# A change to a kernel

A Trainium2 kernel in raw Bass for eight cores. Each change is traced through the code before it is run; then its result is given, and at the end why.

## The inputs

From the reference program:

~~~python
kernel_name = 'mk_sandwich_d1_jaxref_1024_69ee8c'
def setup_inputs(seed: int = 0):
    np.random.seed(seed)
    _w = jnp.asarray
    def _L0_attn_setup():
        import jax, jax.numpy as jnp
        import numpy as np
        B, S, D = (1, 4096, 1024)
        H, W = (16, 512)
        HD = D // H
        key = jax.random.key(seed)
        k1, k2, k3 = jax.random.split(key, 3)
        x = jax.random.normal(k1, (B, S, D), dtype=jnp.float32)
        w_qkv = jax.random.normal(k2, (D, 3 * D), dtype=jnp.float32) * 0.02
        w_out = jax.random.normal(k3, (D, D), dtype=jnp.float32) * 0.02
        return {'x': x, 'w_qkv': w_qkv, 'w_out': w_out}
    _L0_attn_in = _L0_attn_setup()
    def _L0_ffn_setup():
        import jax, jax.numpy as jnp
        import numpy as np
        B, S, D = (1, 2048, 1024)
        I = 2048
        E = 8
        K = 2
        LIMIT = 7.0
        ALPHA = 1.702
        EPS = 1e-05
        def _swiglu(h):
            x_glu = jnp.minimum(h[..., ::2], LIMIT)
            x_lin = jnp.clip(h[..., 1::2], -LIMIT, LIMIT)
            return x_glu * jax.nn.sigmoid(ALPHA * x_glu) * (x_lin + 1.0)
        def _moe(t, gate_w, gate_b, mlp1_w, mlp1_b, mlp2_w, mlp2_b):
            T = t.shape[0]
            logits = t @ gate_w + gate_b
            top_v, top_i = jax.lax.top_k(logits, K)
            probs = jax.nn.softmax(top_v, axis=-1)
            w = jnp.zeros((T, E), t.dtype).at[jnp.arange(T)[:, None], top_i].set(probs)
            def body(acc, ew):
                w1, b1, w2, b2, we = ew
                h = _swiglu(t @ w1 + b1)
                y = h @ w2 + b2
                return (acc + we[:, None] * y, None)
            acc0 = jnp.zeros((T, t.shape[1]), t.dtype)
            acc, _ = jax.lax.scan(body, acc0, (mlp1_w, mlp1_b, mlp2_w, mlp2_b, w.T))
            return acc
        key = jax.random.key(seed)
        ks = jax.random.split(key, 4)
        s = 0.02
        return {'x': jax.random.normal(ks[0], (B, S, D), jnp.float32), 'norm_scale': jnp.ones((D,), jnp.float32), 'gate_w': jax.random.normal(ks[1], (D, E), jnp.float32) * s, 'gate_b': jnp.zeros((E,), jnp.float32), 'mlp1_w': jax.random.normal(ks[2], (E, D, 2 * I), jnp.float32) * s, 'mlp1_b': jnp.zeros((E, 2 * I), jnp.float32), 'mlp2_w': jax.random.normal(ks[3], (E, I, D), jnp.float32) * s, 'mlp2_b': jnp.zeros((E, D), jnp.float32)}
    _L0_ffn_in = _L0_ffn_setup()
    _d = {
        "L0_attn_x": _L0_attn_in["x"],
        "L0_attn_w_qkv": _L0_attn_in["w_qkv"],
        "L0_attn_w_out": _L0_attn_in["w_out"],
        "L0_ffn_norm_scale": _L0_ffn_in["norm_scale"],
        "L0_ffn_gate_w": _L0_ffn_in["gate_w"],
        "L0_ffn_gate_b": _L0_ffn_in["gate_b"],
        "L0_ffn_mlp1_w": _L0_ffn_in["mlp1_w"],
        "L0_ffn_mlp1_b": _L0_ffn_in["mlp1_b"],
        "L0_ffn_mlp2_w": _L0_ffn_in["mlp2_w"],
        "L0_ffn_mlp2_b": _L0_ffn_in["mlp2_b"],
    }
    _x0 = _d["L0_attn_x"]
    _d["L0_attn_x"] = jax.random.normal(jax.random.fold_in(jax.random.key(seed), 1), (8, 2048, 1024), dtype=_x0.dtype)
    del _x0
    return _d
~~~

## The kernel

This version passes the check below. Parts that the changes do not touch are left out, as marked.

~~~python
import numpy as np
import concourse.bass as bass
import concourse.mybir as mybir
from concourse.bass_utils import run_bass_kernel_spmd
from concourse.bass import ds
from concourse.alu_op_type import AluOpType as OP
from contextlib import ExitStack
F32 = mybir.dt.float32
BF16 = mybir.dt.bfloat16
I32 = mybir.dt.int32
AF = mybir.ActivationFunctionType
AX = mybir.AxisListType
S, D, H, HD, W = 2048, 1024, 16, 64, 512
C = S // W
NT = S // 128
KC = D // 128
E, IH = 8, 2048
HC = IH // 128
U, NP = 4, 2
UW, DW = KC * 1024, 4 * D
B = 128
NB = 39
# ... lines 23 to 27 left out
EPS, ALPHA, LIMIT, NEG = 1e-5, 1.702, 7.0, -1.0e30
# ... lines 29 to 37 left out
def schedule():
    out = []
    def add(t, *what):
        out.append((t, len(out), what))
# ... lines 42 to 63 left out
    for g in range(C * KC + 2):
        c, p = g // KC, g % KC
        last = g >= C * KC
# ... lines 67 to 72 left out
        if g > 1:
            nu = units(g - 2)
            for n in range(nu):
                t = g + (n + 0.4) / nu
                add(t, "k", g - 2, n)
                add(t + 0.14, "av", g - 2, n)
                if n % (nu // 2) == nu // 2 - 1:
                    add(t + 0.2, "rec", g - 2, 2 * n // nu)
                    add(t + 0.24, "ao", g - 2, 2 * n // nu)
        if last:
            continue
        kinds = []
        outs = c > 0 and 3 <= p < 7
        vi = g + 2
        if outs:
            kinds.append(("o", c - 1, p - 3, 0))
        if g + 1 < C * KC:
            kinds.append(("qp", g + 1))
        if vi < C * KC:
            kinds.append(("v", vi // 8, vi // 4 % 2, vi % 4))
        if g + 1 < C * KC:
            kinds.append(("kp", g + 1))
        if outs:
            kinds.append(("o", c - 1, p - 3, 1))
        t0 = 0.0
        if c + 1 < C and p >= 4:
            norm(g - 2, c + 1, p - 4)
            add(g + 0.01, "t1T", c + 1, p - 4)
            add(g + 0.05, "t1evict", c + 1, p - 4)
            t0 = 0.15
        w = (0.95 - t0) / max(len(kinds), 1)
        for i, kind in enumerate(kinds):
            group(g + t0 + i * w, g + t0 + (i + 1) * w, *kind)
            add(g + t0 + (i + 1) * w, {"qp": "qevict", "kp": "kevict", "v": "vevict", "o": "oevict"}[kind[0]], *kind[1:])
        if outs:
            residual(add, g, c - 1, p - 3)
    for j in range(4):
        t = C * KC + 2.3 + j
        for h in range(2):
            group(t + 0.2 * h, t + 0.2 * h + 0.2, "o", C - 1, j, h)
            add(t + 0.2 * h + 0.22, "oevict", C - 1, j, h)
        residual(add, t - 0.5, C - 1, j)
    return [what for _, _, what in sorted(out)]
def residual(add, t, c, j):
    add(t - 0.3, "xr", c, j)
# ... lines 118 to 124 stand in the diff
    x_d = nc.dram_tensor("x", [S, D], F32, kind="ExternalInput")
    wqkv_d = nc.dram_tensor("wqkv", [D, 3 * D], F32, kind="ExternalInput")
    wout_d = nc.dram_tensor("wout", [D, D], F32, kind="ExternalInput")
    ns_d = nc.dram_tensor("ns", [1, D], F32, kind="ExternalInput")
# ... lines 129 to 132 left out
    wdn_d = nc.dram_tensor("wdn", [E * NP * 128, 2 * DW], F32, kind="ExternalInput")
    b1_d = nc.dram_tensor("b1", [E, U * 1024], F32, kind="ExternalInput")
    b2_d = nc.dram_tensor("b2", [E, D], F32, kind="ExternalInput")
    y_d = nc.dram_tensor("y", [S, D], F32, kind="ExternalOutput")
    wub_d = nc.dram_tensor("wub", [E * NP * 128, UW], BF16)
    wdb_d = nc.dram_tensor("wdb", [E * NP * 128, 2 * DW], BF16)
    t2_d = nc.dram_tensor("t2", [S, D], BF16)
    zt_d = nc.dram_tensor("zt", [S + B, D], F32)
    x1_d = nc.dram_tensor("x1", [S, D], F32)
    es = ExitStack()
    def sb(n, sh, dt):
        return es.enter_context(nc.sbuf_tensor(n, sh, dt))
    def sem(n):
        return es.enter_context(nc.semaphore(n))
    gwt = sb("gwt", [128, KC * E], F32)
    gbt = sb("gbt", [128, E], F32)
    idf = sb("idf", [128, 128], F32)
# ... lines 150 to 155 left out
    cblk = sb("cblk", [128, NB], F32)
    cpj = sb("cpj", [128, NP], F32)
    cpow = sb("cpow", [128, 40], F32)
# ... lines 159 to 164 stand in the diff
    iota_ok, const_ok = sem("iota_ok"), sem("const_ok")
    x1_st, wbf_st = [sem("x10_st"), sem("x11_st")], [sem(f"wbf{i}_st") for i in range(E)]
    lnvar, lninv, t1_ok, t1T_mm, t1f_ok = sem("lnvar"), sem("lninv"), sem("t1_ok"), sem("t1T_mm"), sem("t1f_ok")
    v_mm, v_ok, qp_mm, qp_ok, kp_mm, kp_ok = sem("v_mm"), sem("v_ok"), sem("qp_mm"), sem("qp_ok"), sem("kp_mm"), sem("kp_ok")
    sc_mm, mx_ok, hl_ok, hlT_mm, hlc_ok = sem("sc_mm"), sem("mx_ok"), sem("hl_ok"), sem("hlT_mm"), sem("hlc_ok")
# ... lines 170 to 175 stand in the diff
    def pA(n):
        return esA.enter_context(nc.psum_tensor(n, [128, 512], F32))
# ... lines 178 to 180 left out
    psP = [pA("psP0"), pA("psP1")]
# ... lines 182 to 189 left out
    xln = sA("xln", [128, 4 * D], F32)
    xre = sA("xre", [128, 2 * D], F32)
# ... lines 192 to 199 left out
    tmpa = sA("tmpa", [128, D], F32)
    lst = sA("lst", [128, 16], F32)
    ost = sA("ost", [128, 16], F32)
    lmv = sA("lmv", [128, 16], F32)
# ... lines 204 to 209 stand in the diff
        return psS[:, h * 512:(h + 1) * 512] if j % 2 == 0 else psT[h][:, :]
# ... lines 211 to 216 stand in the diff
                if c > 0:
                    e.wait_ge(t1_ok, 4 * (c - 1) + j + 1)
                e.dma_start(out=xln[:, j * D:(j + 1) * D],
# ... lines 220 to 228 left out
            elif what == "xr":
                c, j = a
# ... lines 231 to 236 stand in the diff
                c, j = a
                tt = 4 * c + j
# ... lines 239 to 244 stand in the diff
        e.iota(irow[:, :], [[1, 128]], channel_multiplier=0,
               allow_small_or_imprecise_dtypes=True).then_inc(iota_ok, 1)
# ... lines 247 to 272 left out
        for i in range(E):
            r0 = i * NP * 128
            e.dma_start(out=wub_d[r0:r0 + NP * 128, :], in_=wua_d[r0:r0 + NP * 128, :],
                        max_dma_last_dim=8192).then_inc(wbf_st[i], 16)
            e.dma_start(out=wdb_d[r0:r0 + NP * 128, :], in_=wdn_d[r0:r0 + NP * 128, :],
                        max_dma_last_dim=8192).then_inc(wbf_st[i], 16)
    def dve_attn(e):
# ... lines 280 to 295 left out
        for what, *a in ORDER:
# ... lines 297 to 337 left out
            elif what == "shift":
# ... lines 339 to 345 left out
                e.scalar_tensor_tensor(hl[:, 8:16], m, -1.0, hl[:, 0:8], OP.mult, OP.subtract).then_inc(hl_ok, 1)
# ... lines 347 to 352 left out
            elif what == "ao":
# ... lines 354 to 359 left out
                e.tensor_tensor(aout[r, s0:s0 + W], psO[hh][r, :], rec[r, :], OP.mult).then_inc(ao_ok, 1)
            elif what == "ostat":
                c, j = a
# ... lines 363 to 370 stand in the diff
                e.tensor_scalar(ost[:, 14:15], ost[:, 13:14], EPS, None, OP.add).then_inc(ovar, 1)
            elif what == "oadd":
                c, j = a
# ... lines 374 to 383 stand in the diff
                c, j = a
                e.wait_ge(lnvar, 4 * c + j + 1)
                e.activation(lmv[:, 4 * j + 3:4 * j + 4], lmv[:, 4 * j + 2:4 * j + 3], AF.Ln)
                e.drain()
                e.activation(lmv[:, 4 * j + 3:4 * j + 4], lmv[:, 4 * j + 3:4 * j + 4], AF.Exp, scale=-0.5).then_inc(lninv, 1)
            elif what == "orstd":
# ... lines 390 to 393 left out
                e.activation(ost[:, 15:16], ost[:, 15:16], AF.Exp, scale=-0.5).then_inc(oinv, 1)
# ... lines 395 to 405 left out
            elif what == "vevict":
# ... lines 407 to 412 left out
                e.copy(dst[:, :, 0:64], src[:, :, 0, :])
                e.copy(dst[:, :, 128:192], src[:, :, 1, :]).then_inc(v_ok, 1)
            elif what == "oevict":
# ... lines 416 to 424 stand in the diff
                hh, kq = key_tile(g, n)
                qs = 0 if kq < 4 else 128 * (kq - 4)
# ... lines 427 to 429 left out
                e.activation(attnT[:, (u % NA) * W + qs:(u % NA + 1) * W], psT[u % 2][:, qs:512], AF.Exp).then_inc(p_ok, 1)
            elif what == "rec":
# ... lines 432 to 439 left out
                e.activation(rec[r, :], rec[r, :], AF.Exp, scale=-1.0).then_inc(rc_ok, 1)
    def pe_attn(e):
        e.wait_ge(const_ok, 1)
        last = {}
        for what, *a in ORDER:
            if what == "t1T":
# ... lines 446 to 448 left out
                if 0 in last:
                    e.wait_ge(*last[0])
                for kc in range(KC):
                    tr = e.transpose(psPb[:, kc * 128:(kc + 1) * 128],
                                     t1tm[:, (j % 2) * D + kc * 128:(j % 2) * D + (kc + 1) * 128], idb[:, :])
                tr.then_inc(t1T_mm, 1)
                last[0] = (t1f_ok, tt + 1)
            elif what in ("qp", "kp"):
                g, kc = a
                c, hp = g // KC, g % KC
                if kc == 0:
                    e.wait_ge(*last[0])
# ... lines 461 to 465 left out
                mm = e.matmul(psP[0][:, :], wqk[:, m:m + 128], t1fm[c % 2][:, kc * W:(kc + 1) * W],
                              start=(kc == 0), stop=(kc == KC - 1))
                if kc == KC - 1:
                    mm.then_inc(qp_mm if what == "qp" else kp_mm, 1)
            elif what == "v":
                c, half, j, kc = a
                if kc == 0:
                    if 1 in last:
                        e.wait_ge(*last[1])
# ... lines 475 to 477 left out
                mm = e.matmul(psP[1][:, :], t1fm[c % 2][:, kc * W + j * 128:kc * W + (j + 1) * 128],
                              wvb[:, kc * D + half * 512:kc * D + (half + 1) * 512],
                              start=(kc == 0), stop=(kc == KC - 1))
                if kc == KC - 1:
                    mm.then_inc(v_mm, 1)
            elif what == "o":
                c, j, h, dk = a
                tt = 4 * c + j
                if dk == 0:
                    e.wait_ge(ao_ok, 2 * KC * (c + 1))
                    e.wait_ge(wo_in, 16)
                    if c < C - 1:
                        e.wait_ge(*last[1])
                    elif j >= 2:
                        e.wait_ge(oe_ok, 2 * (tt - 2) + h + 1)
                    last[1] = (oe_ok, 2 * tt + h + 1)
                s0 = (KC * c + dk) % NO * W
                mm = e.matmul(out_bank(c, j, h), aout[:, s0 + j * 128:s0 + (j + 1) * 128],
                              woutb[:, dk * D + h * 512:dk * D + (h + 1) * 512],
# ... lines 497 to 502 stand in the diff
                hh, qt = n // 4, n % 4
                h0, h1 = ((g - KC) % NKB * 2 + hh) * W, (g % NKB * 2 + hh) * W
                q = qaug[0:64, ((g % NQ) * 2 + hh) * W + qt * 128:((g % NQ) * 2 + hh) * W + (qt + 1) * 128]
# ... lines 506 to 523 left out
            elif what == "k":
# ... lines 525 to 535 left out
                mm = e.matmul(psT[u % 2][:, qs:512], kaug[:, h0:h0 + 128], qaug[:, q0 + qs:q0 + W],
                              start=True, stop=(kq < 4))
                if kq >= 4:
                    mm = e.matmul(psT[u % 2][:, qs:qs + 128], idb[:, :], mkb[:, :], start=False, stop=True)
# ... lines 540 to 564 left out
    def at(n, sh, dt, off):
        return nc.alloc_sbuf_tensor_at(n, sh, dt, offset=off)
    base = nc.lookup_mloc(mark.name).addr + 32
    wupa = [at(f"wupa{u}", [128, UW], BF16, base + u * 2 * UW) for u in range(NP)]
    o = base + NP * 2 * UW
    wdn = [at(f"wdn{j}", [128, 2 * DW], BF16, o + j * 4 * DW) for j in range(NP)]
    dn0 = o
    o += NP * 4 * DW
    wupc = at("wupc", [128, 2 * NP * UW], BF16, o)
    spare = o + NP * 2 * UW
    o += 2 * NP * 2 * UW
    b1bc = [at(f"b1bc{i}", [128, U * 1024], F32, o + i * 4096 * U) for i in range(2)]
    o += 2 * 4096 * U
    b2bc = at("b2bc", [128, D], F32, o)
# ... lines 579 to 588 left out
    ht = [at(f"ht{i}", [128, 512], BF16, o + i * 1024) for i in range(2)]
    o += 2 * 1024
    hf = [at(f"hf{i}", [128, 4 * B], BF16, o + i * 1024) for i in range(2)]
# ... lines 592 to 603 stand in the diff
        [base + i * 4096 for i in range(4)]
    z_at = [base + 16384 + i * 4096 for i in range(4)] + [dn0 + 32768 + i * 4096 for i in range(8)] + \
        [dn0 + i * 4096 for i in range(4)]
    x1b = [at(f"x1b{i}", [128, D], F32, x1_at[i]) for i in range(NT)]
    zin = [at(f"zin{i}", [128, D], F32, z_at[i]) for i in range(NT)]
    def keep(n, w, dt):
        nonlocal o
        t = at(n, [128, w], dt, o)
        o += -(-(4 if dt != BF16 else 2) * w // 32) * 32
# ... lines 613 to 620 stand in the diff
                 ("lst", 6 * NB), ("tokf", NB), ("emp", NB)):
        sm[n] = keep(n, w, F32)
    nk8 = keep("nk8", E * NTH, F32)
# ... lines 624 to 628 left out
    o = scr
    fst, fmv, frr, fmr = keep("fst", NT * 12, F32), keep("fmv", NT * 2, F32), keep("frr", NT, F32), keep("fmr", NT, F32)
# ... lines 631 to 648 stand in the diff
    xT_mm, hT_mm, tev_ok = sem("xT_mm"), sem("hT_mm"), sem("tev_ok")
    up_mm, g_ok, l_ok, su_ok, h_ok, dn_mm, ye_ok, yw_ok = (sem("up_mm"), sem("g_ok"), sem("l_ok"), sem("su_ok"), sem("h_ok"),
                                                          sem("dn_mm"), sem("ye_ok"), sem("yw_ok"))
    zt_st = sem("zt_st")
    x1_in, z_in = [sem(f"x1{i}_in") for i in range(C)], [sem(f"z{i}_in") for i in range(NT)]
    zv_ok, zi_ok, zm_ok, zn_ok, out_ok, out_st = sem("zv_ok"), sem("zi_ok"), sem("zm_ok"), sem("zn_ok"), sem("out_ok"), sem("out_st")
    def b8(t, n=NT):
        return t.unsqueeze(2).broadcast_to([128, n, E])
    def v8(t):
        return t[:, :].rearrange("p (t e) -> p t e", e=E)
    def turn_h(m):
        return m + 1 + min(-(-m // U), NB - 1)
    def turn_x(b):
        return 0 if b == 0 else turn_h(U * (b - 1)) + 1
# ... lines 663 to 677 stand in the diff
            elif tt == 8:
                e.wait_ge(l_ok, (NB - 1) * U)
            elif tt == 12:
                e.wait_ge(up_mm, (NB - 1) * U + 1)
            e.dma_start(out=x1b[tt][:, :], in_=x1_d[tt * 128:(tt + 1) * 128, :]).then_inc(x1_in[tt // 4], 16)
        e.wait_ge(zt_st, 16 * NB)
        for tt in range(NT):
            e.dma_start(out=zin[tt][:, :], in_=zt_d[tt * 128:(tt + 1) * 128, :]).then_inc(z_in[tt], 16)
        for tt in range(NT):
# ... lines 687 to 689 left out
    def pool_moe(e):
# ... lines 691 to 697 left out
        def add_rows(b):
# ... lines 699 to 701 left out
            e.indirect_dma_start(out=zt_d[:, :], out_offset=bass.IndirectOffsetOnAxis(ap=sidx[:, b:b + 1], axis=0),
                                 in_=ysb[:, :], in_offset=None, compute_op=OP.add).then_inc(zt_st, 16)
        def stage(t, j):
# ... lines 705 to 725 stand in the diff
        e.wait_ge(nxt_ok, 1)
        for j in range(NP):
            stage(0, j)
        for b in range(NB):
            nb = b + 1
            if 1 <= nb < E:
                e.wait_ge(wbf_st[nb], 32)
# ... lines 733 to 735 left out
            if nb < NB:
                if b >= 1:
                    e.wait_ge(l_ok, b * U)
                fetch(b1bc[nb % 2][:, :], b1_d, b1i[:, nb:nb + 1], b_most, b1_in[nb % 2])
                e.wait_ge(up_mm, b * U + 1)
                fetch(wupa[0][:, :], wub_d, dni[:, NP * nb:NP * nb + 1], w_most, up_in[0])
            if b >= 1:
                e.wait_ge(dn_mm, b * U)
                fetch(wdn[1][:, :], wdb_d, dni[:, NP * b + 1:NP * b + 2], w_most, dn_in[1])
            if nb < NB:
                e.wait_ge(up_mm, b * U + 2)
# ... lines 747 to 751 left out
            if nb < NB:
                e.wait_ge(dn_mm, b * U + 2)
# ... lines 754 to 759 left out
        for tt in range(NT):
            e.wait_ge(x1_in[tt // 4], 64)
# ... lines 762 to 778 stand in the diff
            e.matmul(psV[1][:, s * E:NT * E], onesb[:, :], mb[:, 0:(NT - s) * E], start=False, stop=(s == NT - 1))
        for tt in range(NT):
            mm = e.matmul(psY[:, 0:E], onesb[:, :], mb[:, tt * E:(tt + 1) * E], start=(tt == 0), stop=(tt == NT - 1))
        mm.then_inc(rank_mm, 1)
        e.wait_ge(oh_ok, 1)
        for i in range(2 * NT):
            mm = e.matmul(psY[:, 512:512 + 6 * NB], ohr[:, i * 128:(i + 1) * 128], rhs[:, i * 6 * NB:(i + 1) * 6 * NB],
                          start=(i == 0), stop=(i == 2 * NT - 1))
        mm.then_inc(lst_mm, 1)
        pe_xT(e, 0)
        for n in range(NU + 2):
# ... lines 790 to 793 left out
            if 1 <= n <= NU:
# ... lines 795 to 807 stand in the diff
        if k >= 2:
            e.wait_ge(tev_ok, k - 1)
        else:
            e.wait_ge(idx_ok, 1)
        for kc in range(KC):
            tr = e.transpose(psV[k % 2][:, :].bitcast(BF16)[:, kc * 128:(kc + 1) * 128],
                             xtm[b % 2][:, kc * 128:(kc + 1) * 128], idb[:, :])
        tr.then_inc(xT_mm, 1)
    def pe_up(e, n):
# ... lines 817 to 819 left out
        if u < NP:
            e.wait_ge(up_in[u], 16 * (b + 1))
        elif b == 0:
            e.wait_ge(up_in[u], 16)
# ... lines 824 to 829 left out
        for g in range(2):
            for kc in range(KC):
                mm = e.matmul(psU[n % 2][:, g * 512:(g + 1) * 512], xfm[b % 2][:, kc * B:(kc + 1) * B],
                              w[:, w0 + kc * 1024 + g * 512:w0 + kc * 1024 + (g + 1) * 512], start=(kc == 0), stop=(kc == KC - 1))
        mm.then_inc(up_mm, 1)
    def pe_hT(e, m):
# ... lines 836 to 839 left out
        for c in range(4):
            tr = e.transpose(psV[k % 2][:, :].bitcast(BF16)[:, c * 128:(c + 1) * 128], ht[m % 2][:, c * 128:(c + 1) * 128], idb[:, :])
        tr.then_inc(hT_mm, 1)
    def pe_down(e, m):
        b, u = divmod(m, U)
        e.wait_ge(tev_ok, turn_h(m) + 1)
        e.wait_ge(dn_in[u // 2], 16 * (b + 1))
        if u == 0 and b >= 1:
            e.wait_ge(ye_ok, b)
        for c in range(4):
            for t in range(2):
                mm = e.matmul(psY[:, t * 512:(t + 1) * 512], hf[m % 2][:, c * B:(c + 1) * B],
                              wdn[u // 2][:, u % 2 * DW + c * D + t * 512:u % 2 * DW + c * D + (t + 1) * 512],
# ... lines 853 to 882 stand in the diff
            if n < NU:
                e.wait_ge(g_ok, n + 1)
                e.activation(gt[n % 2][:, :], gt[n % 2][:, :], AF.Silu, scale=ALPHA).then_inc(su_ok, 1)
            if n >= 1:
# ... lines 887 to 890 left out
                e.copy(hf[m % 2][:, :], psV[turn_h(m) % 2][:, :].bitcast(BF16)[:, 0:512]).then_inc(tev_ok, 1)
# ... lines 892 to 896 left out
        for tt in range(NT):
# ... lines 898 to 900 left out
            e.activation(frr[:, tt:tt + 1], frr[:, tt:tt + 1], AF.Exp, scale=-0.5).then_inc(zi_ok, 1)
# ... lines 902 to 904 left out
    def act_norm(e, tt):
        e.wait_ge(zm_ok, tt + 1)
        e.activation(zin[tt][:, :], zin[tt][:, :], AF.Identity, scale=frr[:, tt:tt + 1],
                     bias=fmr[:, tt:tt + 1]).then_inc(zn_ok, 1)
    def act_weigh(e, b):
        e.wait_ge(ye_ok, b + 1)
        e.activation(ysb[:, :], ysb[:, :], AF.Copy, scale=wsl[:, b:b + 1]).then_inc(yw_ok, 1)
    def act_xfm(e, b):
        e.wait_ge(xT_mm, b + 1)
# ... lines 914 to 956 stand in the diff
        e.tensor_reduce(s["mx"], lg, AX.X, OP.max)
        e.drain()
        e.tensor_tensor(ky, lg, b8(s["mx"]), OP.is_ge)
# ... lines 960 to 962 left out
        e.tensor_reduce(s["kx"], ky, AX.X, OP.max)
        e.drain()
        e.tensor_tensor(oh1, ky, b8(s["kx"]), OP.is_equal)
        e.drain()
        e.scalar_tensor_tensor(s["lg"], s["oh1"], NEG, s["lg"], OP.mult, OP.add)
# ... lines 968 to 970 left out
        e.tensor_tensor(s["dd"], s["mx2"], s["mx"], OP.subtract).then_inc(gd_ok, 1)
# ... lines 972 to 975 left out
        e.tensor_reduce(s["kx2"], ky2, AX.X, OP.max)
        e.drain()
# ... lines 978 to 984 stand in the diff
        e.reciprocal(p1, s["dd"])
# ... lines 986 to 997 left out
        e.wait_ge(rank_mm, 1)
# ... lines 999 to 1015 left out
        e.tensor_tensor(s["oh1"], s["oh1"], s["pp"], OP.mult)
        e.tensor_tensor(s["oh2"], s["oh2"], s["pp"], OP.mult)
        e.drain()
        e.tensor_reduce(s["pf"][:, 0:NT], oh1, AX.X, OP.add)
# ... lines 1020 to 1026 stand in the diff
        e.drain()
        e.tensor_copy(s["bf"], blki[:, :])
# ... lines 1029 to 1042 left out
        e.drain().then_inc(oh_ok, 1)
# ... lines 1044 to 1148 left out
        for tt in range(NT):
# ... lines 1150 to 1190 left out
def _host_layout(L0_attn_x, L0_attn_w_qkv, L0_attn_w_out, L0_ffn_norm_scale,
# ... lines 1192 to 1200 left out
    def bias(a):
        return a.reshape(E, U, 512)
    wup = np.stack([cols(w1[:, :, 0::2]), cols(w1[:, :, 1::2])], axis=4).reshape(E, U, 128, UW)
    wdn = w2.reshape(E, U, 4, 128, D).transpose(0, 1, 3, 2, 4).reshape(E, NP, 2, 128, DW).transpose(0, 1, 3, 2, 4).reshape(E * NP * 128, 2 * DW)
# ... lines 1205 to 1226 left out
~~~

## The check

Each version is built for the chip and then run in the instruction-level simulator with its race detector on. The run must end, and the outputs must be finite and agree with the reference within bounds. A version can fail by a data race, a semaphore race, a deadlock, NaN or inf, wrong values, a read of memory that it has not written, or a refusal by the build. The simulator fills memory that was never written with NaN and refuses most reads of bytes that still belong to an earlier tile.

## Change 1, to the kernel above

~~~diff
--- before.py
+++ after.py
@@ -118,7 +118,21 @@
     add(t + 1.02, "ostat", c, j)
     add(t + 1.1, "orstd", c, j)
     add(t + 1.2, "oadd", c, j)
-    add(t + 1.6, "x1s", c, j)
+    add(t + 1.25, "x1s", c, j)
+    add(t + 1.26, "xstat", c, j)
+    add(t + 1.32, "xrstd", c, j)
+    add(t + 1.40, "xscale", c, j)
+    add(t + 1.46, "xsinv", c, j)
+    add(t + 1.48, "xn", c, j)
+    add(t + 1.5, "xns", c, j)
+    add(t + 1.54, "xq", c, j)
+    add(t + 1.6, "t2", c, j)
+    add(t + 1.62, "t2s", c, j)
+    for h in range(2):
+        add(t + 1.64 + 0.3 * h, "qT", c, j, h)
+        add(t + 1.70 + 0.3 * h, "qTe", c, j, h)
+        add(t + 1.78 + 0.3 * h, "gate", c, j, h)
+        add(t + 1.86 + 0.3 * h, "ge", c, j, h)
 ORDER = schedule()
 def build_nc():
     nc = bass.Bass("TRN2", target_bir_lowering=False, detect_race_conditions=False)
@@ -159,6 +173,8 @@
     ctt = sb("ctt", [128, 2 * NT], F32)
     irow = sb("irow", [128, 128], F32)
     icol = sb("icol", [128, 1], F32)
+    lgr = sb("lgr", [128, NT * E], F32)
+    xss = sb("xss", [128, NT], F32)
     mark = sb("mark", [128, 8], F32)
     par_in, xl_in, xr_in = sem("par_in"), [sem(f"xl{i}_in") for i in range(4)], [sem("xr0_in"), sem("xr1_in")]
     wv_in, wqk_in, wo_in = [sem("wv0_in"), sem("wv1_in")], [sem("wqk0_in"), sem("wqk1_in")], sem("wo_in")
@@ -170,6 +186,9 @@
     shr_in = [sem("shr0_in"), sem("shr1_in")]
     k_mm, p_ok, av_mm, rc_ok, ao_ok = sem("k_mm"), sem("p_ok"), sem("av_mm"), sem("rc_ok"), sem("ao_ok")
     o_mm, oe_ok, ovar, oinv, x1_ok = sem("o_mm"), sem("oe_ok"), sem("ovar"), sem("oinv"), sem("x1_ok")
+    ns_in, xvar, xri_ok, xv2_ok, xsi_ok, xss_ok = sem("ns_in"), sem("xvar"), sem("xri_ok"), sem("xv2_ok"), sem("xsi_ok"), sem("xss_ok")
+    xn_ok, xn_st, q_ok, t2_ok, t2_st = sem("xn_ok"), sem("xn_st"), sem("q_ok"), sem("t2_ok"), sem("t2_st")
+    qT_mm, qTe_ok, g_mm, ge_ok = sem("qT_mm"), sem("qTe_ok"), sem("g_mm"), sem("ge_ok")
     esA = ExitStack()
     def sA(n, sh, dt):
         return esA.enter_context(nc.sbuf_tensor(n, sh, dt))
@@ -204,6 +223,14 @@
     mxv = sA("mxv", [128, 16], F32)
     hl = sA("hl", [128, 16], BF16)
     srow = [sA(f"srow{i}", [16, 128], BF16) for i in range(2)]
+    nsb = sA("nsb", [128, D], F32)
+    qb = sA("qb", [128, D], F32)
+    qT = sA("qT", [128, D // 2], F32)
+    t2r = sA("t2r", [128, D], BF16)
+    xst = sA("xst", [128, 16], F32)
+    xsc = sA("xsc", [128, 8], F32)
+    def otmp(c, j):
+        return tmpa[:, :] if c < C - 1 else xln[:, j * D:(j + 1) * D]
     def out_bank(c, j, h):
         if c < C - 1:
             return psP[1][:, :]
@@ -211,6 +238,7 @@
     def sp_attn(e):
         e.dma_start(out=gwt[:, :], in_=gw_d[:, :]).then_inc(par_in, 16)
         e.dma_start(out=gbt[:, :], in_=gb_d[:, :]).then_inc(par_in, 16)
+        e.dma_start(out=nsb[:, :], in_=ns_d[0:1, :].broadcast_to([128, D])).then_inc(ns_in, 16)
         for what, *a in ORDER:
             if what == "xl":
                 c, j = a
@@ -231,6 +259,8 @@
                 tt = 4 * c + j
                 if tt >= 2:
                     e.wait_ge(x1_st[j % 2], 16 * (tt // 2))
+                    e.wait_ge(xn_ok, tt - 1)
+                    e.wait_ge(q_ok, tt - 1)
                 e.dma_start(out=xre[:, (j % 2) * D:(j % 2 + 1) * D],
                             in_=x_d[tt * 128:(tt + 1) * 128, :]).then_inc(xr_in[j % 2], 16)
             elif what == "x1s":
@@ -239,6 +269,16 @@
                 e.wait_ge(x1_ok, tt + 1)
                 e.dma_start(out=x1_d[tt * 128:(tt + 1) * 128, :],
                             in_=xre[:, (j % 2) * D:(j % 2 + 1) * D]).then_inc(x1_st[j % 2], 16)
+            elif what == "xns":
+                c, j = a
+                tt = 4 * c + j
+                e.wait_ge(xn_ok, tt + 1)
+                e.dma_start(out=zt_d[tt * 128:(tt + 1) * 128, :], in_=otmp(c, j)).then_inc(xn_st, 16)
+            elif what == "t2s":
+                c, j = a
+                tt = 4 * c + j
+                e.wait_ge(t2_ok, tt + 1)
+                e.dma_start(out=t2_d[tt * 128:(tt + 1) * 128, :], in_=t2r[:, :]).then_inc(t2_st, 16)
     def pool_attn(e):
         e.iota(icol[:, :], [[0, 1]], channel_multiplier=1,
                allow_small_or_imprecise_dtypes=True).then_inc(iota_ok, 1)
@@ -363,8 +403,9 @@
                 tt = 4 * c + j
                 e.wait_ge(oe_ok, 2 * tt + 2)
                 e.drain()
-                e.bn_stats(ost[:, 0:6], tmpa[:, 0:512])
-                e.bn_stats(ost[:, 6:12], tmpa[:, 512:1024])
+                o = otmp(c, j)
+                e.bn_stats(ost[:, 0:6], o[:, 0:512])
+                e.bn_stats(ost[:, 6:12], o[:, 512:1024])
                 e.drain()
                 e.bn_aggr(ost[:, 12:14], ost[:, 0:12])
                 e.drain()
@@ -374,10 +415,54 @@
                 tt = 4 * c + j
                 x = xre[:, (j % 2) * D:(j % 2 + 1) * D]
                 e.wait_ge(oinv, tt + 1)
-                e.tensor_scalar(tmpa[:, :], tmpa[:, :], ost[:, 12:13], ost[:, 15:16], OP.subtract, OP.mult)
+                o = otmp(c, j)
+                e.tensor_scalar(o, o, ost[:, 12:13], ost[:, 15:16], OP.subtract, OP.mult)
                 e.wait_ge(xr_in[j % 2], 16 * (tt // 2 + 1))
                 e.drain()
-                e.tensor_tensor(x, x, tmpa[:, :], OP.add).then_inc(x1_ok, 1)
+                e.tensor_tensor(x, x, o, OP.add).then_inc(x1_ok, 1)
+            elif what == "xstat":
+                c, j = a
+                x = xre[:, (j % 2) * D:(j % 2 + 1) * D]
+                if 4 * c + j >= 1:
+                    e.wait_ge(xn_ok, 4 * c + j)
+                e.drain()
+                e.bn_stats(xst[:, 0:6], x[:, 0:512])
+                e.bn_stats(xst[:, 6:12], x[:, 512:1024])
+                e.drain()
+                e.bn_aggr(xst[:, 12:14], xst[:, 0:12])
+                e.drain()
+                e.tensor_scalar(xsc[:, 0:1], xst[:, 13:14], EPS, None, OP.add).then_inc(xvar, 1)
+            elif what == "xscale":
+                c, j = a
+                tt = 4 * c + j
+                e.wait_ge(xri_ok, tt + 1)
+                e.scalar_tensor_tensor(xsc[:, 2:3], xst[:, 12:13], -1.0, xsc[:, 1:2], OP.mult, OP.mult)
+                e.tensor_tensor(xsc[:, 3:4], xst[:, 13:14], xsc[:, 1:2], OP.mult)
+                e.drain()
+                e.tensor_tensor(xsc[:, 3:4], xsc[:, 3:4], xsc[:, 1:2], OP.mult)
+                e.drain()
+                e.tensor_scalar(xsc[:, 3:4], xsc[:, 3:4], EPS, None, OP.add).then_inc(xv2_ok, 1)
+            elif what == "xq":
+                c, j = a
+                tt = 4 * c + j
+                e.wait_ge(xsi_ok, tt + 1)
+                e.tensor_tensor(xss[:, tt:tt + 1], xsc[:, 4:5], xsc[:, 1:2], OP.mult).then_inc(xss_ok, 1)
+                if tt == 0:
+                    e.wait_ge(ns_in, 16)
+                if tt >= 1:
+                    e.wait_ge(qT_mm, 2 * tt)
+                    e.wait_ge(t2_ok, tt)
+                e.scalar_tensor_tensor(qb[:, :], xre[:, (j % 2) * D:(j % 2 + 1) * D], xst[:, 12:13], nsb[:, :],
+                                       OP.subtract, OP.mult).then_inc(q_ok, 1)
+            elif what == "ge":
+                c, j, h = a
+                tt = 4 * c + j
+                e.wait_ge(g_mm, 2 * tt + h + 1)
+                if h == 0:
+                    e.tensor_copy(lgr[:, tt * E:(tt + 1) * E], psP[1][:, 0:E]).then_inc(ge_ok, 1)
+                else:
+                    e.drain()
+                    e.tensor_tensor(lgr[:, tt * E:(tt + 1) * E], lgr[:, tt * E:(tt + 1) * E], psP[1][:, 0:E], OP.add).then_inc(ge_ok, 1)
     def act_attn(e):
         for what, *a in ORDER:
             if what == "lnrstd":
@@ -416,9 +501,41 @@
                 c, j, h = a
                 tt = 4 * c + j
                 e.wait_ge(o_mm, 2 * tt + h + 1)
-                if h == 0 and tt >= 1:
-                    e.wait_ge(x1_ok, tt)
-                e.copy(tmpa[:, h * 512:(h + 1) * 512], out_bank(c, j, h)).then_inc(oe_ok, 1)
+                if h == 0 and 1 <= tt and c < C - 1:
+                    e.wait_ge(xn_st, 16 * tt)
+                e.copy(otmp(c, j)[:, h * 512:(h + 1) * 512], out_bank(c, j, h)).then_inc(oe_ok, 1)
+            elif what == "xrstd":
+                c, j = a
+                tt = 4 * c + j
+                e.wait_ge(xvar, tt + 1)
+                e.activation(xsc[:, 1:2], xsc[:, 0:1], AF.Ln)
+                e.drain()
+                e.activation(xsc[:, 1:2], xsc[:, 1:2], AF.Exp, scale=-0.5).then_inc(xri_ok, 1)
+            elif what == "xsinv":
+                c, j = a
+                tt = 4 * c + j
+                e.wait_ge(xv2_ok, tt + 1)
+                e.activation(xsc[:, 4:5], xsc[:, 3:4], AF.Ln)
+                e.drain()
+                e.activation(xsc[:, 4:5], xsc[:, 4:5], AF.Exp, scale=-0.5).then_inc(xsi_ok, 1)
+            elif what == "xn":
+                c, j = a
+                e.activation(otmp(c, j), xre[:, (j % 2) * D:(j % 2 + 1) * D], AF.Identity, scale=xsc[:, 1:2],
+                             bias=xsc[:, 2:3]).then_inc(xn_ok, 1)
+            elif what == "t2":
+                c, j = a
+                tt = 4 * c + j
+                e.wait_ge(q_ok, tt + 1)
+                if tt >= 1:
+                    e.wait_ge(t2_st, 16 * tt)
+                e.activation(t2r[:, :], qb[:, :], AF.Copy, scale=xss[:, tt:tt + 1]).then_inc(t2_ok, 1)
+            elif what == "qTe":
+                c, j, h = a
+                tt = 4 * c + j
+                e.wait_ge(qT_mm, 2 * tt + h + 1)
+                if 2 * tt + h >= 1:
+                    e.wait_ge(g_mm, 2 * tt + h)
+                e.copy(qT[:, :], psP[1][:, :]).then_inc(qTe_ok, 1)
             elif what == "k":
                 g, n = a
                 u = KCUM[g] + n
@@ -497,6 +614,26 @@
                               start=(dk == 0), stop=(dk == KC - 1))
                 if dk == KC - 1:
                     mm.then_inc(o_mm, 1)
+            elif what == "qT":
+                c, j, h = a
+                tt = 4 * c + j
+                e.wait_ge(*last[1])
+                e.wait_ge(q_ok, tt + 1)
+                for kc in range(4):
+                    tr = e.transpose(psP[1][:, kc * 128:(kc + 1) * 128], qb[:, h * 512 + kc * 128:h * 512 + (kc + 1) * 128], idf[:, :])
+                tr.then_inc(qT_mm, 1)
+                last[1] = (qTe_ok, 2 * tt + h + 1)
+            elif what == "gate":
+                c, j, h = a
+                tt = 4 * c + j
+                e.wait_ge(qTe_ok, 2 * tt + h + 1)
+                if tt == 0 and h == 0:
+                    e.wait_ge(par_in, 32)
+                for kc in range(4):
+                    mm = e.matmul(psP[1][:, 0:E], qT[:, kc * 128:(kc + 1) * 128], gwt[:, (4 * h + kc) * E:(4 * h + kc + 1) * E],
+                                  start=(kc == 0), stop=(kc == 3))
+                mm.then_inc(g_mm, 1)
+                last[1] = (ge_ok, 2 * tt + h + 1)
             elif what == "q":
                 g, n = a
                 c, hp = g // KC, g % KC
@@ -592,12 +729,6 @@
     o += 2 * 1024
     ysb = at("ysb", [128, D], F32, o)
     o += 4096
-    xres = at("xres", [128, NT * D], F32, spare)
-    qb = [at(f"qb{i}", [128, D], F32, dn0 + i * 4096) for i in range(2)]
-    qT = [at(f"qT{i}", [128, D], F32, dn0 + 8192 + i * 4096) for i in range(2)]
-    nsb = at("nsb", [128, D], F32, dn0 + 16384)
-    t2r = [at(f"t2r{i}", [128, D], BF16, dn0 + 20480 + i * 2048) for i in range(2)]
-    xnr = [at(f"xnr{i}", [128, D], F32, dn0 + 24576 + i * 4096) for i in range(2)]
     ohr = at("ohr", [128, 2 * NT * 128], BF16, spare)
     rhs = at("rhs", [128, 2 * NT * 6 * NB], BF16, spare + 8192)
     x1_at = [spare + i * 4096 for i in range(8)] + [spare + 32768 + 16384 + i * 4096 for i in range(4)] + \
@@ -613,8 +744,7 @@
         return t
     o, scr, scr_end = scr, o, o
     sm = {}
-    for n, w in (("st6", NT * 12), ("mv", NT * 2), ("va", NT), ("rr", NT), ("vr", NT), ("ss", NT),
-                 ("lg", NT * E), ("oh1", NT * E), ("oh2", NT * E), ("ky", NT * E), ("ky2", NT * E), ("mx", NT), ("kx", NT),
+    for n, w in (("lg", NT * E), ("oh1", NT * E), ("oh2", NT * E), ("ky", NT * E), ("ky2", NT * E), ("mx", NT), ("kx", NT),
                  ("mx2", NT), ("kx2", NT), ("dd", NT), ("pp", NT * E), ("sk2", NB), ("chg", 40), ("cvs", NB * NP), ("pf", 2 * NT), ("bf", 2 * NT), ("rf", 2 * NT), ("ne", E),
                  ("nkm", E * E), ("nbk", E), ("incl", E), ("bas", E), ("tot", 1), ("bm", NB), ("bc8", NB * E), ("pq", NB * E),
                  ("ebf", NB), ("skp", NB), ("wr", NB), ("nb", NB), ("kk", NB), ("msk", 40), ("m2", 2), ("b2f", NB), ("wrem", 2 * NT), ("wgt", 2 * NT),
@@ -631,18 +761,12 @@
     o = scr_end
     dni, sti, mski, b1i, b2i = keep("dni", NB * NP, I32), keep("sti", NB * NP, I32), keep("mski", 2, I32), keep("b1i", NB, I32), keep("b2i", NB, I32)
     gidx, sidx, wsl = keep("gidx", NB, I32), keep("sidx", NB, I32), keep("wsl", NB, F32)
-    xmv, xrr, xmr = keep("xmv", 2 * NT, F32), keep("xrr", NT, F32), keep("xmr", NT, F32)
     assert o <= SB_END
     psU = [esB.enter_context(nc.psum_tensor(f"psU{i}", [128, 1024], F32)) for i in range(2)]
     psV = [esB.enter_context(nc.psum_tensor(f"psV{i}", [128, 512], F32)) for i in range(2)]
     psY = esB.enter_context(nc.psum_tensor("psY", [128, 1024], F32))
-    ns_in, xst_ok, xri_ok, xv2_ok, xsi_ok = sem("ns_in"), sem("xst_ok"), sem("xri_ok"), sem("xv2_ok"), sem("xsi_ok")
-    xs_ok, q_ok, t2_ok, xn_ok, qT_mm, qTa_ok, qTb_ok, g_mm = (sem("xs_ok"), sem("q_ok"), sem("t2_ok"), sem("xn_ok"), sem("qT_mm"),
-                                                             sem("qTa_ok"), sem("qTb_ok"), sem("g_mm"))
-    gd_ok, ge_ok, mb_ok, rank_mm, oh_ok, lst_mm, idx_ok = (sem("gd_ok"), sem("ge_ok"), sem("mb_ok"), sem("rank_mm"), sem("oh_ok"),
+    gd_ok, gx_ok, mb_ok, rank_mm, oh_ok, lst_mm, idx_ok = (sem("gd_ok"), sem("gx_ok"), sem("mb_ok"), sem("rank_mm"), sem("oh_ok"),
                                                           sem("lst_mm"), sem("idx_ok"))
-    t2_st, xn_st = [sem("t20_st"), sem("t21_st")], [sem("xn0_st"), sem("xn1_st")]
-    x1r_in = [sem(f"x1r{i}_in") for i in range(C)]
     b1_in, b2_in = [sem("b10_in"), sem("b11_in")], sem("b2_in")
     up_in, st_in, cp_ok, dn_in, nxt_ok = [sem(f"up{u}_in") for u in range(U)], [sem(f"st{j}_in") for j in range(NP)], sem("cp_ok"), [sem(f"dn{j}_in") for j in range(NP)], sem("nxt_ok")
     xtm_in = [sem(f"xtm{i}_in") for i in range(2)]
@@ -663,15 +787,6 @@
     def sp_moe(e):
         for i in range(2):
             e.wait_ge(x1_st[i], 8 * NT)
-        for cc in range(C):
-            e.dma_start(out=xres[:, cc * 4 * D:(cc + 1) * 4 * D].rearrange("p (t d) -> p t d", d=D),
-                        in_=x1_d[cc * W:(cc + 1) * W, :].rearrange("(t p) d -> p t d", p=128)).then_inc(x1r_in[cc], 16)
-        e.dma_start(out=nsb[:, :], in_=ns_d[0:1, :].broadcast_to([128, D])).then_inc(ns_in, 16)
-        for tt in range(NT):
-            e.wait_ge(t2_ok, tt + 1)
-            e.dma_start(out=t2_d[tt * 128:(tt + 1) * 128, :], in_=t2r[tt % 2][:, :]).then_inc(t2_st[tt % 2], 16)
-            e.wait_ge(xn_ok, tt + 1)
-            e.dma_start(out=zt_d[tt * 128:(tt + 1) * 128, :], in_=xnr[tt % 2][:, :]).then_inc(xn_st[tt % 2], 16)
         for tt in range(NT):
             if tt == 0:
                 e.wait_ge(cp_ok, NP * (NB - 1))
@@ -705,21 +820,18 @@
             fetch(wupc[:, (NP + j) * UW:(NP + j + 1) * UW], wuc_d, sti[:, NP * t + j:NP * t + j + 1], w_most, st_in[j])
         for i in range(2):
             e.wait_ge(x1_st[i], 8 * NT)
+        e.wait_ge(xn_st, 16 * NT)
+        e.wait_ge(t2_st, 16 * NT)
+        e.wait_ge(wbf_st[0], 32)
+        for u in range(NP):
+            e.dma_start(out=wupa[u][:, :], in_=wub_d[u * 128:(u + 1) * 128, :]).then_inc(up_in[u], 16)
+        e.dma_start(out=b1bc[0][:, :], in_=b1_d[0:1, :].broadcast_to([128, U * 1024])).then_inc(b1_in[0], 16)
+        e.dma_start(out=b2bc[:, :], in_=b2_d[0:1, :].broadcast_to([128, D])).then_inc(b2_in, 16)
+        for j in range(NP):
+            e.dma_start(out=wdn[j][:, :], in_=wdb_d[j * 128:(j + 1) * 128, :]).then_inc(dn_in[j], 16)
         for j in range(NP):
             e.dma_start(out=wupc[:, j * UW:(j + 1) * UW], in_=wuc_d[j * 128:(j + 1) * 128, :],
                         max_dma_last_dim=8192).then_inc(up_in[NP + j], 16)
-        e.wait_ge(wbf_st[0], 32)
-        for u in range(NP):
-            e.dma_start(out=wupa[u][:, :], in_=wub_d[u * 128:(u + 1) * 128, :]).then_inc(up_in[u], 16)
-        e.wait_ge(g_mm, NT)
-        for i in range(2):
-            e.wait_ge(t2_st[i], 8 * NT)
-            e.wait_ge(xn_st[i], 8 * NT)
-        for j in range(NP):
-            e.dma_start(out=wdn[j][:, :], in_=wdb_d[j * 128:(j + 1) * 128, :]).then_inc(dn_in[j], 16)
-        e.wait_ge(xn_ok, NT)
-        e.dma_start(out=b1bc[0][:, :], in_=b1_d[0:1, :].broadcast_to([128, U * 1024])).then_inc(b1_in[0], 16)
-        e.dma_start(out=b2bc[:, :], in_=b2_d[0:1, :].broadcast_to([128, D])).then_inc(b2_in, 16)
         e.wait_ge(idx_ok, 1)
         tokens(0)
         tokens(1)
@@ -762,17 +874,6 @@
             e.wait_ge(zn_ok, tt + 1)
             e.tensor_tensor(x1b[tt][:, :], x1b[tt][:, :], zin[tt][:, :], OP.add).then_inc(out_ok, 1)
     def pe_moe(e):
-        for tt in range(NT):
-            e.wait_ge(q_ok, tt + 1)
-            if tt >= 2:
-                e.wait_ge(qTa_ok, tt - 1)
-                e.wait_ge(qTb_ok, tt - 1)
-            for kc in range(KC):
-                tr = e.transpose(psU[tt % 2][:, kc * 128:(kc + 1) * 128], qb[tt % 2][:, kc * 128:(kc + 1) * 128], idf[:, :])
-            tr.then_inc(qT_mm, 1)
-            if tt >= 1:
-                pe_gate(e, tt - 1)
-        pe_gate(e, NT - 1)
         e.wait_ge(mb_ok, 1)
         e.matmul(psV[1][:, 0:NT * E], ust[:, :], mb[:, :], start=True, stop=False)
         for s in range(1, NT):
@@ -795,13 +896,6 @@
                 pe_hT(e, n - 1)
             if n % U == 1 and n // U + 1 < NB:
                 pe_xT(e, n // U + 1)
-    def pe_gate(e, tt):
-        e.wait_ge(qTa_ok, tt + 1)
-        e.wait_ge(qTb_ok, tt + 1)
-        for kc in range(KC):
-            mm = e.matmul(psV[0][:, tt * E:(tt + 1) * E], qT[tt % 2][:, kc * 128:(kc + 1) * 128],
-                          gwt[:, kc * E:(kc + 1) * E], start=(kc == 0), stop=(kc == KC - 1))
-        mm.then_inc(g_mm, 1)
     def pe_xT(e, b):
         k = turn_x(b)
         e.wait_ge(xtm_in[b % 2], 16 * (b // 2 + 1))
@@ -853,30 +947,8 @@
                               start=(u == 0 and c == 0), stop=(u == U - 1 and c == 3))
         mm.then_inc(dn_mm, 1)
     def act_moe(e):
-        e.wait_ge(xst_ok, 1)
-        e.activation(sm["rr"][:, :], sm["va"][:, :], AF.Ln)
-        e.drain()
-        e.activation(xrr[:, :], sm["rr"][:, :], AF.Exp, scale=-0.5).then_inc(xri_ok, 1)
-        e.wait_ge(xv2_ok, 1)
-        e.activation(sm["vr"][:, :], sm["vr"][:, :], AF.Ln)
-        e.drain()
-        e.activation(sm["vr"][:, :], sm["vr"][:, :], AF.Exp, scale=-0.5).then_inc(xsi_ok, 1)
-        e.wait_ge(xs_ok, 1)
-        for tt in range(NT):
-            e.wait_ge(q_ok, tt + 1)
-            if tt >= 2:
-                e.wait_ge(t2_st[tt % 2], 16 * (tt // 2))
-            e.activation(t2r[tt % 2][:, :], qb[tt % 2][:, :], AF.Copy, scale=sm["ss"][:, tt:tt + 1]).then_inc(t2_ok, 1)
-            e.wait_ge(qT_mm, tt + 1)
-            if tt >= 2:
-                e.wait_ge(g_mm, tt - 1)
-            e.copy(qT[tt % 2][:, 512:1024], psU[tt % 2][:, 512:1024]).then_inc(qTb_ok, 1)
-            if tt >= 2:
-                e.wait_ge(xn_st[tt % 2], 16 * (tt // 2))
-            e.activation(xnr[tt % 2][:, :], xres[:, tt * D:(tt + 1) * D], AF.Identity, scale=xrr[:, tt:tt + 1],
-                         bias=xmr[:, tt:tt + 1]).then_inc(xn_ok, 1)
         e.wait_ge(gd_ok, 1)
-        e.activation(sm["dd"][:, :], sm["dd"][:, :], AF.Exp).then_inc(ge_ok, 1)
+        e.activation(sm["dd"][:, :], sm["dd"][:, :], AF.Exp).then_inc(gx_ok, 1)
         act_xfm(e, 0)
         for n in range(NU + 1):
             b, u = divmod(n, U)
@@ -914,43 +986,9 @@
         e.copy(xfm[b % 2][:, :], psV[turn_x(b) % 2][:, :].bitcast(BF16)).then_inc(tev_ok, 1)
     def dve_moe(e):
         s = {n: t[:, :] for n, t in sm.items()}
-        for tt in range(NT):
-            if tt % 4 == 0:
-                e.wait_ge(x1r_in[tt // 4], 16)
-            e.bn_stats(sm["st6"][:, 12 * tt:12 * tt + 6], xres[:, tt * D:tt * D + 512])
-            e.bn_stats(sm["st6"][:, 12 * tt + 6:12 * tt + 12], xres[:, tt * D + 512:(tt + 1) * D])
-        e.drain()
-        for tt in range(NT):
-            e.bn_aggr(xmv[:, 2 * tt:2 * tt + 2], sm["st6"][:, 12 * tt:12 * tt + 12])
-        e.drain()
-        mean, var = [xmv[:, :].rearrange("p (t s) -> p t s", s=2)[:, :, i] for i in range(2)]
-        e.tensor_scalar(s["va"], var, EPS, None, OP.add).then_inc(xst_ok, 1)
-        e.wait_ge(xri_ok, 1)
-        e.tensor_tensor(s["vr"], var, xrr[:, :], OP.mult)
-        e.scalar_tensor_tensor(xmr[:, :], mean, -1.0, xrr[:, :], OP.mult, OP.mult)
-        e.drain()
-        e.tensor_tensor(s["vr"], s["vr"], xrr[:, :], OP.mult)
-        e.drain()
-        e.tensor_scalar(s["vr"], s["vr"], EPS, None, OP.add).then_inc(xv2_ok, 1)
-        e.wait_ge(xsi_ok, 1)
-        e.tensor_tensor(s["ss"], s["vr"], xrr[:, :], OP.mult).then_inc(xs_ok, 1)
-        e.wait_ge(ns_in, 16)
-        for tt in range(NT + 1):
-            if tt < NT:
-                if tt >= 2:
-                    e.wait_ge(qT_mm, tt - 1)
-                    e.wait_ge(t2_ok, tt - 1)
-                e.scalar_tensor_tensor(qb[tt % 2][:, :], xres[:, tt * D:(tt + 1) * D], xmv[:, 2 * tt:2 * tt + 1],
-                                       nsb[:, :], OP.subtract, OP.mult).then_inc(q_ok, 1)
-            if tt >= 1:
-                e.wait_ge(qT_mm, tt)
-                if tt >= 3:
-                    e.wait_ge(g_mm, tt - 2)
-                e.tensor_copy(qT[(tt - 1) % 2][:, 0:512], psU[(tt - 1) % 2][:, 0:512]).then_inc(qTa_ok, 1)
-        e.wait_ge(g_mm, NT)
         lg, oh1, oh2, ky, ky2 = v8(sm["lg"]), v8(sm["oh1"]), v8(sm["oh2"]), v8(sm["ky"]), v8(sm["ky2"])
         desc = cdesc[:, :].unsqueeze(1).broadcast_to([128, NT, E])
-        e.tensor_tensor(lg, v8(psV[0][:, 0:NT * E]), b8(s["ss"]), OP.mult)
+        e.tensor_tensor(lg, v8(lgr), b8(xss[:, :]), OP.mult)
         e.drain()
         e.tensor_tensor(lg, lg, gbt[:, :].unsqueeze(1).broadcast_to([128, NT, E]), OP.add)
         e.drain()
@@ -978,7 +1016,7 @@
         e.tensor_tensor(oh2, ky2, b8(s["kx2"]), OP.is_equal)
         e.drain()
         e.tensor_tensor(mb[:, :], s["oh1"], s["oh2"], OP.add).then_inc(mb_ok, 1)
-        e.wait_ge(ge_ok, 1)
+        e.wait_ge(gx_ok, 1)
         p1, p2 = s["wgt"][:, 0:NT], s["wgt"][:, NT:2 * NT]
         e.tensor_scalar(s["dd"], s["dd"], 1.0, None, OP.add)
         e.drain()
@@ -1020,7 +1058,6 @@
         e.tensor_reduce(s["pf"][:, NT:2 * NT], oh2, AX.X, OP.add)
         e.drain()
         e.tensor_copy(posi[:, :], s["pf"])
-        e.wait_ge(xn_ok, NT)
         e.drain()
         e.tensor_scalar(blki[:, :], posi[:, :], 7, None, OP.arith_shift_right)
         e.tensor_scalar(rowi[:, :], posi[:, :], 127, None, OP.bitwise_and)
~~~

### Trace

1. Hunks in order.
 - `residual` gains x1s at t+1.25, then xstat, xrstd, xscale, xsinv, xn, xns, xq, t2, t2s, and per half qT, qTe, gate, ge.
 - New `lgr`, `xss` and sems are allocated. `nsb`, `qb`, `qT`, `t2r` move into the attention scope, `xst`, `xsc` are new there, and `otmp` picks `tmpa` (c<3) or an `xln` slot (c=3).
 - SP loads `nsb`. xr adds waits on `xn_ok` and `q_ok`, and xns/t2s stores are added.
 - DVE uses `otmp` and adds xstat, xscale, xq, ge.
 - ACT oevict waits `xn_st` instead of `x1_ok`, and xrstd, xsinv, xn, t2, qTe are added.
 - PE adds qT and gate on `psP[1]` with `last[1]`.
 - The MoE side loses its second norm and gate pass, `ge_ok` there becomes `gx_ok`, and pool prefetches are reordered.

2. Scalars of one tile. DVE xstat writes `xsc[:,0:1]` and raises `xvar`. ACT xrstd waits `e.wait_ge(xvar, tt + 1)`, then has Ln, drain, Exp and `xri_ok`. DVE xscale waits `xri_ok`, and its write of `xsc[:,2:3]` precedes a drain and `xv2_ok`. ACT xsinv waits `xv2_ok`. Does xn, which has no wait of its own, read `xsc[:,1:2]` or `xsc[:,2:3]` early? ACT has already passed `e.wait_ge(xv2_ok, tt + 1)` at +1.46, before xn at +1.48, and that covers both writes.

3. Reuse of `xsc` and `xst` by the next tile. xstat waits `e.wait_ge(xn_ok, 4 * c + j)`, so the previous xn has read its scalars. xq of the previous tile is earlier on DVE, and `e.drain()` follows before the overwrite. That reuse is ordered.

4. Reuse of `tmpa`. The new wait in oevict is `if h == 0 and 1 <= tt and c < C - 1: e.wait_ge(xn_st, 16 * tt)`. Only SP's xns raises `xn_st`, after `e.wait_ge(xn_ok, tt + 1)`. `xn_ok` is raised only by ACT's xn. The wait therefore protects the store's bytes, but it makes ACT depend on an ACT instruction of the previous tile. The question is whether that xn lies earlier in `ORDER`.

5. Times for tiles 0 and 1 (c=0, j=0 and 1). Tile 0 comes from g=11: c=1, p=3, `residual(add, 11, 0, 0)`. Its entries are ostat 12.02, orstd 12.10, oadd 12.20, x1s 12.25, xstat 12.26, xrstd 12.32, xscale 12.40, xsinv 12.46, xn 12.48, xns 12.50.
 Tile 1 comes from g=12: c=1, p=4. `outs` is true and c+1=2 < 4, so t0=0.15. The kinds are o half 0, qp, v (vi=14 < 32), kp and o half 1, five in all, so w=(0.95-0.15)/5=0.16. The entry `add(g + t0 + (i + 1) * w, ...)` with i=0 places oevict(0,1,0) at 12.31.

6. ACT's stream, as `act_attn` walks `ORDER` in sorted order: orstd(tile 0) at 12.10, oevict(0,1,0) at 12.31, xrstd(tile 0) at 12.32, xsinv at 12.46, xn at 12.48. At 12.31 tt=1, h=0, c=0 < 3, so ACT waits `xn_st` >= 16. At that moment `xn_st` is 0. The first 16 come from xns(tile 0), which needs `xn_ok` >= 1, which needs ACT's instruction at 12.48. ACT's queue is strict FIFO by the Trainium skill's PSUM page, so 12.48 cannot pass the wait at 12.31.

7. Could another increment of `xn_st` release it? The printed changes hold one `then_inc(xn_st, 16)`, in SP's xns. The semaphore is new in this diff, so left-out unchanged lines cannot raise it. The old wait was `x1_ok` >= 1, raised by DVE's oadd at 12.20 after orstd at 12.10, both before 12.31. That explains why the former form advanced: the release point moved from 12.20 to after 12.50.

8. A middle and a last case. Tile 6 (g=21, p=5, c=2) has the same w, so oevict h=0 is at 21.31 and tile 5's xn at 20+1.48=21.48: same cycle. Tile 4 (g=19, p=3) has its evict at 19.19 against tile 3's xn at 14+1.48=15.48, so that one would pass. Tile 11 (g=30, p=6, c=3): c+1<C is false, t0=0; vi=32 gives no v; kinds are o, qp, kp, o, w=0.2375, evict at 30.2375 against tile 10's xn at 30.48, a cycle again. Tiles 12 to 15 skip the wait. The first to bite is tile 1.

9. `psP[1]` on PE. Tile 3's qT h=0 is at 14+1.64=15.64. At g=15 (p=7) the kinds are qp, v, kp, with w=0.8/3, so v runs 15.417 to 15.683. The spread inside `group` is left out; if it is even, qT falls before the last v matmul. In the tail, o(3,1,0) spans 35.3 to 35.5 and tile 12's qT is at 35.44. `last[1] = (oe_ok, 2 * tt + h + 1)` was set at dk=0, so qT would wait for the evict of an unfinished group. This would be a second cycle, subject to unseen lines, and comes later than step 6.

10. The gate's operands: fp32 transposes of `qb` into fp32 `psP[1]`, ACT copying to `qT`, DVE reading one PSUM input in ge. `e.wait_ge(*last[1])` and `e.wait_ge(qTe_ok, ...)` order the bank's writes and reads. Within ge, h=1 adds to `lgr` after `e.drain()`. These are legal and ordered.

11. `xln` for c=3: tile 12 writes slot 0 from ACT after t1evict of chunk 3. The printed transpose `t1T` feeds `t1T_mm`, but the t1 write and its `t1_ok` wait are on lines left out. No further `xl` load targets those slots.

12. MoE removals. `xn_st` and `t2_st` are awaited at 16*NT in pool before the first prefetch, replacing the per-parity waits. The old `ge_ok` handshake is renamed to `gx_ok` on both ACT and DVE. `lg` now reads `lgr` and `xss`, both written by DVE itself. These sections are never reached if step 6 holds.

13. Weighing: the cycle of step 6 rests wholly on printed lines and on no timing. ACT stops at oevict(0,1,0), SP stops at xns(tile 0), DVE stops at xscale(tile 0) waiting `xri_ok`, and PE stops soon after, at o half 1 of tile 1 or before. The possible cycles of step 9 come later. The forecast is a deadlock in the attention phase, at the second token tile.

Verdict before the run: it deadlocks (chance of passing: 2 in 100).

### Result

The version deadlocked.

~~~text
DeadlockException: Deadlock detected!
simulate(): machine quiescent with 5 timeline(s) still parked — deadlock:
  Core 0: ACT waits for SP, SP waits for ACT.
  Core 0: ACT is stuck at I-2834 (EventSemaphore, just before kernel.py:506): xn_st (Sem159) is 0 and must be >= 16. SP I-116 (DMACopy, kernel.py:276) would add 16, but comes 1 instruction after I-115, where SP is stuck; 15 more instructions would add to it.
  Core 0: SP is stuck at I-115 (EventSemaphore, just before kernel.py:276): xn_ok (Sem158) is 0 and must be >= 1. ACT I-2861 (Activation, kernel.py:523) would add 1, but comes 27 instructions after I-2834, where ACT is stuck; 15 more instructions would add to it.
  Core 0: DVE is stuck at I-964 (EventSemaphore, just before kernel.py:439): xri_ok (Sem154) is 0 and must be >= 1. ACT I-2839 (Activation, kernel.py:513) would add 1, but comes 5 instructions after I-2834, where ACT is stuck; 15 more instructions would add to it.
  Core 0: PL is stuck at I-9847 (EventSemaphore, just after kernel.py:317): barrier_Pool_Activation_PE_DVE_SP_gather (Sem96) is 0 and must be >= 4. ACT I-9839 (EventSemaphore, just after kernel.py:538) would add 1, but comes 1853 instructions after I-2834, where ACT is stuck; 7 more instructions would add to it.
  Core 0: PE is stuck at I-6169 (EventSemaphore, just before kernel.py:673): p_ok (Sem143) is 101 and must be >= 102. ACT I-2842 (Activation, kernel.py:547) would add 1, but comes 8 instructions after I-2834, where ACT is stuck; 346 more instructions would add to it.
~~~

## Trying a fix

Step 6 found it: ACT I-2834 is `oevict` of tile 1, awaiting `xn_st` 16; SP I-115 awaits `xn_ok` from ACT I-2861, tile 0's `xn`. A repair must put `xn` before the next eviction in `ORDER`, and, for step 9, the gate chain outside `psP[1]` groups.

~~~diff
--- before.py
+++ after.py
@@ -85,13 +85,14 @@
         outs = c > 0 and 3 <= p < 7
         vi = g + 2
-        if outs:
-            kinds.append(("o", c - 1, p - 3, 0))
+        if outs and vi < C * KC:
+            kinds.append(("v", vi // 8, vi // 4 % 2, vi % 4))
         if g + 1 < C * KC:
             kinds.append(("qp", g + 1))
-        if vi < C * KC:
+        if not outs and vi < C * KC:
             kinds.append(("v", vi // 8, vi // 4 % 2, vi % 4))
         if g + 1 < C * KC:
             kinds.append(("kp", g + 1))
         if outs:
+            kinds.append(("o", c - 1, p - 3, 0))
             kinds.append(("o", c - 1, p - 3, 1))
         t0 = 0.0
@@ -119,19 +120,19 @@
     add(t + 1.1, "orstd", c, j)
     add(t + 1.2, "oadd", c, j)
-    add(t + 1.25, "x1s", c, j)
-    add(t + 1.26, "xstat", c, j)
-    add(t + 1.32, "xrstd", c, j)
-    add(t + 1.40, "xscale", c, j)
-    add(t + 1.46, "xsinv", c, j)
-    add(t + 1.48, "xn", c, j)
-    add(t + 1.5, "xns", c, j)
-    add(t + 1.54, "xq", c, j)
-    add(t + 1.6, "t2", c, j)
-    add(t + 1.62, "t2s", c, j)
+    add(t + 1.21, "x1s", c, j)
+    add(t + 1.22, "xstat", c, j)
+    add(t + 1.23, "xrstd", c, j)
+    add(t + 1.24, "xscale", c, j)
+    add(t + 1.25, "xsinv", c, j)
+    add(t + 1.26, "xn", c, j)
+    add(t + 1.27, "xns", c, j)
+    add(t + 1.28, "xq", c, j)
+    add(t + 1.29, "t2", c, j)
+    add(t + 1.30, "t2s", c, j)
     for h in range(2):
-        add(t + 1.64 + 0.3 * h, "qT", c, j, h)
-        add(t + 1.70 + 0.3 * h, "qTe", c, j, h)
-        add(t + 1.78 + 0.3 * h, "gate", c, j, h)
-        add(t + 1.86 + 0.3 * h, "ge", c, j, h)
+        add(t + 1.32 + 0.045 * h, "qT", c, j, h)
+        add(t + 1.33 + 0.045 * h, "qTe", c, j, h)
+        add(t + 1.34 + 0.045 * h, "gate", c, j, h)
+        add(t + 1.35 + 0.045 * h, "ge", c, j, h)
 ORDER = schedule()
 def build_nc():
~~~

Each `xn` now stands at t+1.26, while the next tile's first eviction comes at t+1.71 or later. Both gate halves lie between 1.32 and 1.395: after `v` in output steps, before `v` at p=7, and before the next `o` group. Buffer-reuse waits on left-out lines for the earlier `v` and `kp` groups are the main new risk, likely met. The untested second phase could still hide a fault. Chance of passing: 77 in 100.

The patched version passed the check.

The patched version passed and was not run on a chip. The patch cures the fault: the `xn_st` wait stays and its producer now precedes it in `ORDER`. The try's "must" is too strong: a second `tmpa` buffer, if room were made for it in SBUF, with the wait on the store of two tiles back, would also break this cycle without moving `xn`. It gives up the early slot of `o` half 0 and the chain's spread over the next step, and puts `v` first there. The gate window was not proven alone; it assumes that the left-out `group` stays inside its bounds, and the forecast guessed at left-out reuse waits.

## Why change 1 failed

The deciding rule is in the code plus a skill page: ACT's queue is strict FIFO, so a wait on it can never be met by an event that needs a later ACT instruction. Before the change `oadd` was the last user of `tmpa`, so `x1_ok` both protected the buffer and came early enough. The change made `xn` and its store the last users. A chip would hang too (not run).

The trace in hindsight. Steps 4 to 6 decided it: the wait, its only producer, and their order on ACT. Step 8's recounted times hold too.

Step 13's parking places for ACT, SP and DVE match the message; its PE place was a loose bound, and PE stopped on `p_ok`.

Step 9 rested on the spread inside the left-out `group`, and the failing run never reached it, so its cycles stay unproven. In the patched version tile 3's first `qT` is at 15.32, before `v` begins at about 15.417, and tile 12's is at 35.12, before the tail group at 35.3; no run tested that move alone.

Step 10 was wrong to call the bank's accesses ordered. `gate` waits for `qTe_ok` but not for `last[1]`, so nothing keeps it out of an `o` group that PE has opened in `psP[1]` since the transpose. At g=28 tile 8's first `gate` stands at 28.78, and the slot of `o` half 1 runs from 28.76 to 28.95. If the left-out `group` spreads its matmuls evenly, the gate's first matmul, with `start=True`, falls inside that sum and spoils it. The failing run stopped before this; the patched order puts both halves of the chain clear of those slots. Step 11 rested in part on left-out lines. Step 12's sections were reached in the patched version, which passed.

To carry over. When a wait in a software-pipelined order is moved to a later event, follow that event back to its producers, and through the waits that stand in front of them on other engines, and check that nothing they need sits later on the waiting engine's own in-order queue, with the order's times computed for the tightest tile.
